# Self-attention: the placement of heads in the score tile and the order of the score matmuls

A Trainium2 kernel in raw Bass, reviewed for correctness before it was run.

## The reference

~~~python
import numpy as np
import jax
import jax.numpy as jnp
def _softmax(x, axis=-1):
    return jax.nn.softmax(x, axis=axis)
def _gelu(x):
    return jax.nn.gelu(x, approximate=True)
def _silu(x):
    return jax.nn.silu(x)
def _sigmoid(x):
    return jax.nn.sigmoid(x)
def _layernorm(x, axis=-1, eps=1e-05):
    m = jnp.mean(x, axis=axis, keepdims=True)
    v = jnp.var(x, axis=axis, keepdims=True)
    return (x - m) / jnp.sqrt(v + eps)
def _scatter_add(tgt, idx, src, axis=0):
    return tgt.at[idx].add(src)
def _segment_sum(src, seg, n):
    return jax.ops.segment_sum(src, seg, n)
kernel_name = 'mk_perceiver_d1_seqx_r2_2d3ca2'
def setup_inputs(seed: int=0):
    np.random.seed(seed)
    _w = jnp.asarray
    def _rec_inputs():
        import jax
        import jax.numpy as jnp
        _rk = jax.random.key(seed)
        x = -0.0002928 + 1 * jax.random.normal(jax.random.fold_in(_rk, 1), (64, 64, 512), jnp.float32)
        _lenS = 64 - jax.random.randint(jax.random.fold_in(_rk, 7), (64,), 0, max(1, 64 // 4) + 1, jnp.int32)
        _lenS2 = 512 - jax.random.randint(jax.random.fold_in(_rk, 8), (64,), 0, max(1, 512 // 4) + 1, jnp.int32)
        _ctx_1024P = jax.random.normal(jax.random.fold_in(_rk, 11), (64, 16, 512), jnp.float32)
        _ctx_1024c = jax.random.dirichlet(jax.random.fold_in(_rk, 511), 0.3 * jnp.ones((16,), jnp.float32), (64, 512))
        _ctx_1024t = jnp.einsum('bsk,bkd->bsd', _ctx_1024c, _ctx_1024P)
        _ctx_1024t = _ctx_1024t * jax.lax.rsqrt(jnp.mean(jnp.square(_ctx_1024t)) + 1e-12) * 0.953939
        ctx_1024 = -1.39393e-06 + 0.999914 * (_ctx_1024t + 0.3 * jax.random.normal(jax.random.fold_in(_rk, 611), (64, 512, 512), jnp.float32))
        _validS = jnp.arange(64)[None, :] < _lenS[:, None]
        _validS2 = jnp.arange(512)[None, :] < _lenS2[:, None]
        _causal = jnp.tril(jnp.ones((64, 64), dtype=bool))
        mask_1x1xSxS2_bk1 = jnp.broadcast_to(_validS2[0:1, None, None, :], (1, 1, 64, 512))
        return (x, ctx_1024, mask_1x1xSxS2_bk1)
    x, ctx_1024, mask_1x1xSxS2_bk1 = _rec_inputs()
    def _L0_xattn_setup():
        import jax, jax.numpy as jnp
        import numpy as np
        HEADS = 16
        D_MODEL = 512
        D_K = D_MODEL // HEADS
        B, S = (2, 1024)
        key = jax.random.key(seed)
        k = jax.random.split(key, 7)
        Q = jax.random.normal(k[0], (B, S, D_MODEL), dtype=jnp.float32)
        K = jax.random.normal(k[1], (B, S, D_MODEL), dtype=jnp.float32)
        V = jax.random.normal(k[2], (B, S, D_MODEL), dtype=jnp.float32)
        mask = jnp.triu(jnp.ones((S, S), dtype=bool), k=1)[None, None, :, :]
        scale = 1.0 / np.sqrt(D_MODEL)
        W_Q = jax.random.normal(k[3], (D_MODEL, D_MODEL), dtype=jnp.float32) * scale
        W_K = jax.random.normal(k[4], (D_MODEL, D_MODEL), dtype=jnp.float32) * scale
        W_V = jax.random.normal(k[5], (D_MODEL, D_MODEL), dtype=jnp.float32) * scale
        W_O = jax.random.normal(k[6], (D_MODEL, D_MODEL), dtype=jnp.float32) * scale
        return {'Q': Q, 'K': K, 'V': V, 'mask': mask, 'W_Q': W_Q, 'W_K': W_K, 'W_V': W_V, 'W_O': W_O}
    _L0_xattn_all = _L0_xattn_setup()
    _L0_xattn_in = {k: v for k, v in _L0_xattn_all.items() if k in ('W_Q', 'W_K', 'W_V', 'W_O')}
    del _L0_xattn_all
    def _L0_attn_setup():
        import jax, jax.numpy as jnp
        import numpy as np
        EMBED_DIM = 512
        NUM_HEADS = 16
        TOP_K = 64
        key = jax.random.key(seed)
        ks = jax.random.split(key, 9)
        B, S, E = (2, 1024, EMBED_DIM)
        sc = 1.0 / np.sqrt(E)
        inp = {'x': jax.random.normal(ks[0], (B, S, E), dtype=jnp.float32)}
        names = ['Wq', 'bq', 'Wk', 'bk', 'Wv', 'bv', 'Wo', 'bo']
        for i, n in enumerate(names):
            if n.startswith('W'):
                inp[n] = jax.random.normal(ks[i + 1], (E, E), dtype=jnp.float32) * sc
            else:
                inp[n] = jnp.zeros((E,), dtype=jnp.float32)
        return inp
    _L0_attn_all = _L0_attn_setup()
    _L0_attn_in = {k: v for k, v in _L0_attn_all.items() if k in ('Wq', 'bq', 'Wk', 'bk', 'Wv', 'bv', 'Wo', 'bo')}
    del _L0_attn_all
    def _L0_ffn_setup():
        import jax, jax.numpy as jnp
        import numpy as np
        EPS = 1e-05
        def _quantize(W):
            gamma = jnp.mean(jnp.abs(W))
            return jnp.clip(jnp.round(W / (gamma + EPS)), -1.0, 1.0)
        key = jax.random.key(seed)
        k_x, k_w1, k_b1, k_w2, k_b2 = jax.random.split(key, 5)
        n_embd = 512
        d_ff = 4 * n_embd
        B, S = (4, 2048)
        bound1 = 1.0 / np.sqrt(n_embd)
        bound2 = 1.0 / np.sqrt(d_ff)
        x = jax.random.normal(k_x, (B, S, n_embd), dtype=jnp.float32)
        W1 = jax.random.uniform(k_w1, (d_ff, n_embd), jnp.float32, -bound1, bound1)
        b1 = jax.random.uniform(k_b1, (d_ff,), jnp.float32, -bound1, bound1)
        W2 = jax.random.uniform(k_w2, (n_embd, d_ff), jnp.float32, -bound2, bound2)
        b2 = jax.random.uniform(k_b2, (n_embd,), jnp.float32, -bound2, bound2)
        return {'x': x, 'W1': W1, 'b1': b1, 'W2': W2, 'b2': b2}
    _L0_ffn_all = _L0_ffn_setup()
    _L0_ffn_in = {k: v for k, v in _L0_ffn_all.items() if k in ('W1', 'b1', 'W2', 'b2')}
    del _L0_ffn_all
    return {'x': x, 'ctx_1024': ctx_1024, 'mask_1x1xSxS2_bk1': mask_1x1xSxS2_bk1, 'L0_xattn_W_Q': _L0_xattn_in['W_Q'], 'L0_xattn_W_K': _L0_xattn_in['W_K'], 'L0_xattn_W_V': _L0_xattn_in['W_V'], 'L0_xattn_W_O': _L0_xattn_in['W_O'], 'L0_attn_Wq': _L0_attn_in['Wq'], 'L0_attn_bq': _L0_attn_in['bq'], 'L0_attn_Wk': _L0_attn_in['Wk'], 'L0_attn_bk': _L0_attn_in['bk'], 'L0_attn_Wv': _L0_attn_in['Wv'], 'L0_attn_bv': _L0_attn_in['bv'], 'L0_attn_Wo': _L0_attn_in['Wo'], 'L0_attn_bo': _L0_attn_in['bo'], 'L0_ffn_W1': _L0_ffn_in['W1'], 'L0_ffn_b1': _L0_ffn_in['b1'], 'L0_ffn_W2': _L0_ffn_in['W2'], 'L0_ffn_b2': _L0_ffn_in['b2']}
def reference(x, ctx_1024, mask_1x1xSxS2_bk1, L0_xattn_W_Q, L0_xattn_W_K, L0_xattn_W_V, L0_xattn_W_O, L0_attn_Wq, L0_attn_bq, L0_attn_Wk, L0_attn_bk, L0_attn_Wv, L0_attn_bv, L0_attn_Wo, L0_attn_bo, L0_ffn_W1, L0_ffn_b1, L0_ffn_W2, L0_ffn_b2):
    import jax
    import jax.numpy as jnp
    def _L0_xattn_ref(Q, K, V, mask, W_Q, W_K, W_V, W_O):
        import jax, jax.numpy as jnp
        import numpy as np
        HEADS = 16
        D_MODEL = 512
        D_K = D_MODEL // HEADS
        B, S = (2, 1024)
        q = Q @ W_Q.T
        k = K @ W_K.T
        v = V @ W_V.T
        def split(x):
            b, s, _ = x.shape
            return x.reshape(b, s, HEADS, D_K).transpose(0, 2, 1, 3)
        q, k, v = (split(q), split(k), split(v))
        e = jnp.einsum('bhqd,bhkd->bhqk', q, k) / jnp.sqrt(jnp.float32(D_K))
        e = jnp.where(mask, -jnp.inf, e)
        w = jax.nn.softmax(e, axis=-1)
        a = jnp.einsum('bhqk,bhkd->bhqd', w, v)
        b = a.shape[0]
        heads = a.transpose(0, 2, 1, 3).reshape(b, -1, D_MODEL)
        return heads @ W_O.T
    def _L0_attn_ref(x, Wq, bq, Wk, bk, Wv, bv, Wo, bo):
        import jax, jax.numpy as jnp
        import numpy as np
        EMBED_DIM = 512
        NUM_HEADS = 16
        TOP_K = 64
        B, S, E = x.shape
        H = NUM_HEADS
        D = E // H
        k = min(TOP_K, S)
        def proj(W, b):
            return (x @ W.T + b).reshape(B, S, H, D).transpose(0, 2, 1, 3)
        Q, K, V = (proj(Wq, bq), proj(Wk, bk), proj(Wv, bv))
        scores = jnp.einsum('bhqd,bhkd->bhqk', Q, K) / jnp.sqrt(jnp.float32(D))
        _, topi = jax.lax.top_k(scores, k)
        bb = jnp.arange(B)[:, None, None, None]
        hh = jnp.arange(H)[None, :, None, None]
        qq = jnp.arange(S)[None, None, :, None]
        sparse_mask = jnp.zeros_like(scores).at[bb, hh, qq, topi].set(1.0)
        attn = jax.nn.softmax(scores * sparse_mask, axis=-1)
        out = jnp.einsum('bhqk,bhkd->bhqd', attn, V)
        out = out.transpose(0, 2, 1, 3).reshape(B, S, E)
        return out @ Wo.T + bo
    def _L0_ffn_ref(x, W1, b1, W2, b2):
        import jax, jax.numpy as jnp
        import numpy as np
        EPS = 1e-05
        def _quantize(W):
            gamma = jnp.mean(jnp.abs(W))
            return jnp.clip(jnp.round(W / (gamma + EPS)), -1.0, 1.0)
        Wq1 = _quantize(W1)
        Wq2 = _quantize(W2)
        h = jax.nn.relu(jnp.einsum('bsd,fd->bsf', x, Wq1) + b1)
        out = jnp.einsum('bsf,df->bsd', h, Wq2) + b2
        return out
    x = x + _L0_xattn_ref(_layernorm(x, axis=-1), ctx_1024, ctx_1024, mask_1x1xSxS2_bk1, L0_xattn_W_Q, L0_xattn_W_K, L0_xattn_W_V, L0_xattn_W_O)
    x = x + _L0_attn_ref(_layernorm(x, axis=-1), L0_attn_Wq, L0_attn_bq, L0_attn_Wk, L0_attn_bk, L0_attn_Wv, L0_attn_bv, L0_attn_Wo, L0_attn_bo)
    x = x + _L0_ffn_ref(_layernorm(x, axis=-1), L0_ffn_W1, L0_ffn_b1, L0_ffn_W2, L0_ffn_b2)
    return x
_drawn_inputs = setup_inputs
def setup_inputs(seed=0):
    import zlib
    import numpy as np
    out = dict(_drawn_inputs(seed))
    spreads = {'L0_attn_bq': (0.0, 0.753),
     'L0_attn_bk': (0.0, 2.0),
     'L0_attn_bv': (0.0, 0.1),
     'L0_attn_bo': (0.0, 0.1)}
    factors = {'L0_ffn_b1': 44.529, 'L0_ffn_b2': 64.0}
    for name, (base, spread) in spreads.items():
        noise = np.random.default_rng([zlib.crc32(name.encode()), seed]).standard_normal(out[name].shape)
        drawn = base * np.exp(spread * noise) if base else spread * noise
        out[name] = jnp.asarray(drawn.astype(out[name].dtype))
    for name, factor in factors.items():
        out[name] = (out[name] * factor).astype(out[name].dtype)
    return out
~~~

## The kernel before

This version passed the check below.

Parts that the change does not touch are left out, as marked.

~~~python
from collections import namedtuple
from contextlib import ExitStack
import concourse.bass as bass
import concourse.mybir as mybir
F32 = mybir.dt.float32
F32R = mybir.dt.float32r
I32 = mybir.dt.int32
U8 = mybir.dt.uint8
ALU = mybir.AluOpType
ACT = mybir.ActivationFunctionType
AXIS = mybir.AxisListType
P = 128
BATCHES, SEQ, D, KEYS = 64, 64, 512, 512
HEADS = 16
DK = D // HEADS
DC = D // P
PAIRS = HEADS // 2
TOKENS = BATCHES * SEQ
FF = 4 * D
FC = FF // P
KEY_TILES = KEYS // P
SCORE_SCALE = float(DK) ** -0.5
MASKED = -1e30
LN_EPS = 1e-5
QUANT_EPS = 1e-5
Unit = namedtuple("Unit", "half off")
def later(u, n):
    return Unit(u.half, u.off + n)
def parity(u):
    return u.off % 2
def number(u):
    return u.half * 2 + u.off
def is_unit(u, n):
    return isinstance(u.half, int) and number(u) == n
def total(u, per_unit, k=0):
    return u.half * (2 * per_unit) + (per_unit * u.off + k)
def total_of_parity(u, per_unit, k=0):
    return u.half * per_unit + (per_unit * (u.off // 2) + k)
def wait(eng, sem, value):
    if not (isinstance(value, int) and value <= 0):
        eng.wait_ge(sem, value)
class Banks:
# ... lines 43 to 46 left out
    def before(self, u, name=None, kind="full"):
        if u is None:
            return self.prologue.index(name)
        fewer = self.per - len(self.uses["last_but_one"]) if kind == "last" else 0
        n = self.uses[kind].index(name) if name else 0
        return self.first + self.per * u.off - fewer + n
    def at(self, u, name, kind="full"):
        j = self.before(u, name, kind)
        earlier = (j + 1 - j % 2) // 2
        return j % 2, earlier if u is None else u.half * self.per + earlier
    def drained(self, bank, units=0):
        n = self.first
        if units:
            n += self.per * (units - 2) + len(self.uses["last_but_one"]) + len(self.uses["last"])
        return (n + 1 - bank) // 2
def run_steps(eng, units, step):
    step(Unit(0, 0), "full")
    step(Unit(0, 1), "full")
    with eng.Fori(1, units // 2 - 1) as half:
        step(Unit(half, 0), "full")
        step(Unit(half, 1), "full")
    step(Unit(units // 2 - 1, 0), "last_but_one")
    step(Unit(units // 2 - 1, 1), "last")
def build(nc, x, ctx, mask, w_cross, w_self, bq, bk, bv, bo, w1, b1, w2, b2,
          out):
    x1 = nc.dram_tensor("x1", (TOKENS, D), F32, kind="Internal").ap()
    x2 = nc.dram_tensor("x2", (TOKENS, D), F32, kind="Internal").ap()
    outer = ExitStack()
    with outer:
        def sem(name):
            return outer.enter_context(nc.semaphore(name))
        def sems(name):
            return [sem(f"{name}_{i}") for i in range(2)]
        def sb(stack, name, shape, dt=F32):
            return stack.enter_context(nc.sbuf_tensor(name, shape, dt))
        PJ = [outer.enter_context(nc.psum_tensor(f"project_{i}", [P, 512], F32)) for i in range(2)]
        S = outer.enter_context(nc.psum_tensor("scores", [P, 1024], F32))
        PT = outer.enter_context(nc.psum_tensor("probs_t_psum", [P, 1024], F32))
        PV = outer.enter_context(nc.psum_tensor("attended_t", [P, 2, 512], F32))
        YB = [S[:, 0:512], S[:, 512:1024], PT[:, 0:512], PT[:, 512:1024]]
        XB = [PV[:, 0, :], PV[:, 1, :]]
# ... lines 88 to 107 left out
        with ExitStack() as st:
            q_pad = sb(st, "q_pad", [P, DC, 2, 4, 2, SEQ])
            ck_t = sb(st, "cross_k_t", [P, 2, DC, 4, P])
            cx = sb(st, "cross_x", [P, 2, 2, D])
            cxn = sb(st, "cross_x_norm", [P, 2, D])
            cxt_hi = sb(st, "cross_xt_hi", [P, DC, 4 * SEQ], F32R)
            cxt_lo = sb(st, "cross_xt_lo", [P, DC, 4 * SEQ], F32R)
            c_sp = sb(st, "cross_scores_probs", [P, 2048])
            c_p = c_sp[:, 1024:2048]
# ... lines 117 to 137 left out
        with ExitStack() as st:
            sw_hi = sb(st, "self_w_hi", [P, 4, DC, D], F32R)
            sw_lo = sb(st, "self_w_lo", [P, 4, DC, D], F32R)
            sq_t = sb(st, "self_q_t", [P, 2, DC, 4, SEQ])
            sk_t = sb(st, "self_k_t", [P, 2, DC, 4, SEQ])
            sres = sb(st, "self_residual", [P, 2, 2, D])
            sv = sb(st, "self_v", [P, 2, 2, D])
# ... lines 145 to 147 left out
            bo_sb = sb(st, "bo_sb", [P, D])
            sxt_hi = sb(st, "self_xt_hi", [P, DC, 4 * SEQ], F32R)
            sxt_lo = sb(st, "self_xt_lo", [P, DC, 4 * SEQ], F32R)
            s_p = sb(st, "self_probs", [P, 1024])
            s_pt = sb(st, "self_probs_t", [P, 1024])
            sat_hi = sb(st, "self_at_hi", [P, DC, P], F32R)
            sat_lo = sb(st, "self_at_lo", [P, DC, P], F32R)
            f_scratch = sb(st, "ff_weight_scratch", [P, 512])
            s_stages = [sq_t[:].rearrange("p a c b s -> p (a c b s)"),
                        sk_t[:].rearrange("p a c b s -> p (a c b s)"),
                        sv[:].rearrange("p a t d -> p (a t d)"),
                        sres[:].rearrange("p a t d -> p (a t d)")]
# ... lines 160 to 207 left out
        C = Phase("cross")
# ... lines 209 to 211 left out
        G = Phase("self")
# ... lines 213 to 235 left out
        def split_products(e, out_ap, pairs, before_last=None):
            n = 0
            last = None
            for s_hi, s_lo, m_hi, m_lo in pairs:
                for a, b in ((s_hi, m_hi), (s_hi, m_lo), (s_lo, m_hi)):
                    if before_last and n == 3 * len(pairs) - 1:
                        before_last()
                    last = nc.tensor.matmul(out_ap, a, b, start=(n == 0),
                                            stop=(n == 3 * len(pairs) - 1))
                    n += 1
            return last
        W_ORDER = (1, 0, 2, 3)
        c_stages = [cv[:, 0].rearrange("p j d -> p (j d)"), cv[:, 1].rearrange("p j d -> p (j d)"),
# ... lines 249 to 276 left out
        def exponentials_of(e, ph, n, buf, groups, scores_in, probs):
            wait(e, ph.s_bias, n(1))
            width = 1024 // groups
            for g in range(groups):
                cols = slice(g * width, g * width + width)
                last = nc.scalar.activation(probs[:, cols], scores_in[:, cols], ACT.Exp,
                                            bias=exp_bias[:, buf, g:g + 1], scale=SCORE_SCALE,
# ... lines 284 to 295 left out
        S_UNITS, NT = TOKENS // (4 * SEQ), 2
# ... lines 297 to 316 left out
        class Cross:
            def __init__(self, kt):
                self.kt, self.b = kt, 4 // kt
                self.units = BATCHES // self.b
                self.tokens = self.b * SEQ
                self.nt = max(1, self.b // 2)
                self.tp = min(P, self.tokens)
# ... lines 324 to 336 left out
        def cross_sync(e, K):
# ... lines 338 to 346 left out
            def step(u, kind):
# ... lines 348 to 354 left out
                else:
                    bank, before = K.banks.at(later(u, -1), "V3", "last_but_one")
                    e.wait_ge(C.pj_free[bank], before + 1)
                    load_self_w(e, 2)
# ... lines 359 to 368 left out
                for t in range(K.nt):
                    bank, before = K.banks.at(u, f"O{t}", kind)
                    wait(e, C.pj_free[bank], before + 1)
                    e.dma_start(K.x1[number(u), t], cx[0:K.tp, parity(u), t, :]) \
# ... lines 373 to 385 left out
        def cross_pe(e, K):
            def begin(u, name, kind="full"):
                bank, before = K.banks.at(u, name, kind)
                wait(e, C.pj_free[bank], before)
                return bank
            def k_proj(u, v, m):
                bank = begin(u, f"K{m}")
                if m == 0:
                    wait(e, ctx_lo_ready, total(v, 1, 1))
                w = slice(m * P, m * P + P)
                split_products(e, PJ[bank][:], [
                    (cw_hi[:, 1, c, w], cw_lo[:, 1, c, w],
# ... lines 398 to 405 left out
            def x_transpose(u, v, t):
                bank = begin(u, f"X{t}")
                wait(e, C.xn, total(v, K.nt, t + 1))
                for c in range(DC):
                    last = nc.tensor.transpose(PJ[bank][:, c * P:c * P + P],
                                               cxn[:, t, c * P:c * P + P], ident[:])
                last.then_inc(C.pj_full[bank], 1)
            def q_proj(u, n):
                bank = begin(u, f"Q{n}")
                if n == 0:
                    for t in range(K.nt):
                        b, before = K.banks.at(u, f"X{t}")
                        wait(e, C.pj_free[b], before + 1)
                for i in range(2):
                    w = slice((2 * n + i) * P, (2 * n + i + 1) * P)
                    last = split_products(e, PJ[bank][:, 256 * i:256 * i + K.tokens], [
                        (cw_hi[:, 0, c, w], cw_lo[:, 0, c, w],
                         cxt_hi[:, c, 0:K.tokens], cxt_lo[:, c, 0:K.tokens]) for c in range(DC)])
                last.then_inc(C.pj_full[bank], 1)
            def scores(u, q):
                wait(e, C.s_free, total(u, 4, q))
                n = K.kt * P
                for i in range(PAIRS // K.kt):
                    pair = i if K.kt == 1 else q * (PAIRS // K.kt) + i
                    batch = q if K.kt == 1 else 0
                    keys = (ck_t[:, parity(u), pair // 2, q, :] if K.kt == 1 else
                            ck_t[:, parity(u), pair // 2, :, :].rearrange("p j k -> p (j k)"))
                    last = nc.tensor.matmul(
                        S[:, i * n:(i + 1) * n],
                        q_pad[:, pair // 2, pair % 2, batch, :, :].rearrange("p a s -> p (a s)"),
                        keys, start=True, stop=True)
                last.then_inc(C.s_full, 1)
            def transposes(u, q):
                wait(e, C.pt_ready, total(u, 4, q))
                wait(e, C.p_norm, total(u, 4, q + 1))
                for i in range(8):
                    last = nc.tensor.transpose(PT[:, i * P:i * P + P], c_p[:, i * P:i * P + P],
                                               ident[:])
                last.then_inc(C.pt_full, 1)
            def attend(u, q):
# ... lines 446 to 449 left out
                for i in range(HEADS // K.kt):
                    head = i if K.kt == 1 else q * (HEADS // K.kt) + i
                    rows = slice(DK * (head % 4), DK * (head % 4) + DK)
                    col = (head // 4) * K.tp + (SEQ * (q % 2) if K.kt == 1 else 0)
                    for k in range(K.kt):
                        at = ((i // 2) * K.kt + k) * P + SEQ * (head % 2)
                        last = nc.tensor.matmul(
                            PV[rows, t, col:col + SEQ],
                            cv[:, parity(u), q if K.kt == 1 else k, DK * head:DK * head + DK],
                            c_pt[:, at:at + SEQ], start=(k == 0), stop=(k == K.kt - 1))
                last.then_inc(C.pv_done, 1)
            def o_proj(u, t, kind):
# ... lines 462 to 466 left out
            def step(u, kind):
                more, ahead = kind != "last", kind == "full"
                v = later(u, 1)
                if is_unit(u, 0):
                    bank, before = K.banks.at(None, "Q1")
                else:
                    bank, before = K.banks.at(later(u, -1), "Q1",
                                              "last_but_one" if kind == "last" else "full")
                e.wait_ge(C.pj_free[bank], before + 1)
# ... lines 476 to 536 left out
        def cross_act(e, K):
            def full(u, name, kind="full"):
                bank, before = K.banks.at(u, name, kind)
                wait(e, C.pj_full[bank], before + 1)
                return bank
            def keys_out(u, v, m):
                bank = full(u, f"K{m}")
# ... lines 544 to 555 left out
            def queries_out(u, n):
                bank = full(u, f"Q{n}")
                chunks = PJ[bank][:].rearrange("p (i b s) -> p i b s", i=2, s=SEQ)
                for r in range(4):
                    rows = slice(DK * r, DK * r + DK)
                    last = nc.scalar.activation(
                        q_pad[rows, 2 * n:2 * n + 2, r // 2, 0:K.b, r % 2, :],
                        chunks[rows, :, 0:K.b, :], ACT.Copy)
                last.then_inc(C.pj_free[bank], 1)
            def exponentials(u, q):
                exponentials_of(e, C, lambda k: total(u, 4, q + k), q % 2, PAIRS // K.kt, c_s[q % 2],
                                c_p)
            def probs_t_out(u, q):
# ... lines 569 to 627 left out
        def cross_dve(e, K):
            def full(u, name, kind="full"):
                bank, before = K.banks.at(u, name, kind)
                wait(e, C.pj_full[bank], before + 1)
                return bank
            def ln_statistics(v):
                wait(e, C.x_in[parity(v)], total_of_parity(v, 16 * K.nt, 16 * K.nt))
# ... lines 635 to 659 left out
            def values_out(u, v, j):
                bank = full(u, f"V{j}")
                nc.vector.tensor_copy(cv[:, parity(v), j, :], PJ[bank][:]) \
                    .then_inc(C.pj_free[bank], 1)
            groups, n_keys = PAIRS // K.kt, K.kt * P
            def maxima(u, q):
                rows = lambda a: a[:].rearrange("p (g k) -> p g k", g=groups)
                wait(e, C.s_full, total(u, 4, q + 1))
                nc.vector.tensor_tensor(
                    rows(c_s[q % 2]), rows(S),
                    mask_bias[:, KEYS - n_keys:KEYS].unsqueeze(1).to_broadcast([P, groups, n_keys]),
                    ALU.add).then_inc(C.s_free, 1)
                wait(e, C.s_free, total(u, 4, q + 1))
                row_bias(e, C, lambda k: total(u, 4, q + k), q % 2, groups, rows(c_s[q % 2]))
            def divide(u, q):
                divide_by_sums(e, C, lambda k: total(u, 4, q + k), groups, c_p)
# ... lines 676 to 726 left out
                if ahead:
                    split_ctx(later(u, 2))
                if not more:
                    self_ln_statistics(e, Unit(0, 0))
                    e.wait_ge(G.stats, NT)
                    self_ln_normalise(e, Unit(0, 0))
                a_lo(u, K.nt - 1)
                if more:
                    values_out(u, v, 3)
                else:
                    self_w_lo(e, 2)
                    residual(u, K.nt - 1, kind)
            first = Unit(0, 0)
            split_ctx(first)
            ln_statistics(first)
            e.wait_ge(C.stats, K.nt)
            cross_w_lo(e, 1)
            e.wait_ge(pads_ready, 2)
            ln_normalise(first)
            cross_w_lo(e, 2)
            for t in range(K.nt):
                x_lo(None, first, t)
            values_out(None, first, 0)
            values_out(None, first, 1)
            cross_w_lo(e, 3)
            values_out(None, first, 2)
            values_out(None, first, 3)
            split_ctx(later(first, 1))
            e.wait_ge(w_lo_ready, 4)
            run_steps(e, K.units, step)
        def rstd_of(e, agg, eps, done, v, per, rows):
            for t in range(per):
                wait(e, agg, total(v, per, t + 1))
                e.tensor_tensor(var_eps[0:rows, t, :], mean_var[0:rows, t, 1:2], ln_eps[0:rows, :],
                                ALU.add).then_inc(eps, 1)
                wait(e, eps, total(v, per, t + 1))
                e.tensor_tensor(rstd[0:rows, t, :], var_eps[0:rows, t, :], minus_half[0:rows, :],
                                ALU.pow).then_inc(done, 1)
        def cross_pool(e, K):
            def step(u, kind):
                more, ahead = kind != "last", kind == "full"
                if more:
                    rstd_of(e, C.agg, C.eps, C.rstd, later(u, 1), K.nt, K.tp)
            rstd_of(e, C.agg, C.eps, C.rstd, Unit(0, 0), K.nt, K.tp)
            run_steps(e, K.units, step)
        F_UNITS, FT, LEAD = TOKENS // (4 * P), 4, 2
        f_x2 = x2.rearrange("(u t p) d -> u t p d", t=FT, p=P)
        f_out = out.rearrange("(u t p) d -> u t p d", t=FT, p=P)
        W_SUMS = PV[:, 0, 0:2]
        flat_q = [t[:].rearrange("p a b -> p (a b)").rearrange("p (k n) -> p k n", n=512)
                  for t in (w1_q, w2_q)]
        def ff_ln_statistics(e, v):
            wait(e, fx_in[parity(v)], total_of_parity(v, 16 * FT, 16 * FT))
            for t in range(FT):
                nc.vector.bn_stats(stats[:, t, :], fx[:, parity(v), t, :]).then_inc(f_stats, 1)
        def ff_ln_aggregate(e):
            for t in range(FT):
                nc.vector.bn_aggr(mean_var[:, t, :], stats[:, t, :]).then_inc(f_agg, 1)
        def ff_ln_normalise(e, v, t):
            wait(e, f_rstd, total(v, FT, t + 1))
            wait(e, xb_full, total(v, FT, t - 1))
            nc.vector.tensor_scalar(fxn[:, t % 2, :], fx[:, parity(v), t, :],
                                    mean_var[:, t, 0:1], rstd[:, t, :],
                                    ALU.subtract, ALU.mult).then_inc(f_xn, 1)
        def ff_x_transpose(e, v, t):
            wait(e, xb_free, total(v, FT, t - 1))
            wait(e, f_xn, total(v, FT, t + 1))
            for c in range(DC):
                last = nc.tensor.transpose(XB[t % 2][:, c * P:c * P + P],
                                           fxn[:, t % 2, c * P:c * P + P], ident[:])
            last.then_inc(xb_full, 1)
        def ff_x_hi(e, v, t):
            wait(e, xb_full, total(v, FT, t + 1))
            nc.scalar.activation(fxt_hi[parity(v)][:, :, t * P:t * P + P],
                                 XB[t % 2].rearrange("p (c s) -> p c s", c=DC),
                                 ACT.Copy).then_inc(fxt_hi_ready, 1)
        def ff_x_lo(e, v, t):
            wait(e, fxt_hi_ready, total(v, FT, t + 1))
            nc.vector.tensor_tensor(fxt_lo[parity(v)][:, :, t * P:t * P + P],
                                    XB[t % 2].rearrange("p (c s) -> p c s", c=DC),
                                    fxt_hi[parity(v)][:, :, t * P:t * P + P].bitcast(F32),
                                    ALU.subtract).then_inc(xb_free, 1)
        LAST_TILE, ALL_TILES = Cross(1), Cross(KEY_TILES)
        block = outer.enter_context(nc.Block())
        s_full_uses = ["Q0", "Q1", "K0", "K1", "V0", "V1", "X0", "O0", "X1", "O1"]
        SB = Banks(["X0", "X1", "Q0", "Q1", "K0", "K1", "V0", "V1", "Y0", "Y1"], s_full_uses,
                   [n for n in s_full_uses if n[0] != "X"], [n for n in s_full_uses if n[0] == "O"])
        by_batch = lambda a: a[:].rearrange("p c (b s) -> p b c s", s=SEQ)
        s_attended_t = lambda t: (PV[:, :, 256 * t:256 * t + 256]
                                  .rearrange("p b (c s) -> p b c s", s=SEQ))
        SLOT = [(pair % 2) * 4 + pair // 2 for pair in range(PAIRS)]
        def self_sync(e):
            def step(u, kind):
                if kind == "full":
                    load_self_x(e, later(u, 2))
                elif kind == "last":
                    bank, before = SB.at(later(u, -1), "V1", "last_but_one")
                    wait(e, G.pj_free[bank], before + 1)
                    for i in range(2):
                        e.wait_ge(G.stored[i], 16 * NT * (S_UNITS // 2 - 1))
                    e.dma_start(b2_sb[:], b2.unsqueeze(0).to_broadcast([P, D])) \
                        .then_inc(ff_bias_in, 16)
                    for n in range(2):
                        for t in range(FT):
                            e.dma_start(fx[:, n, t, :], f_x2[n, t]).then_inc(fx_in[n], 16)
                if not is_unit(u, 0):
                    store(later(u, -1), 1, "last_but_one" if kind == "last" else "full")
                store(u, 0, kind)
                if kind == "last":
                    store(u, 1, kind)
            def store(u, t, kind):
                bank, before = SB.at(u, f"O{t}", kind)
                wait(e, G.pj_free[bank], before + 1)
                e.dma_start(s_x2[number(u), t], sres[:, parity(u), t, :]) \
                    .then_inc(G.stored[parity(u)], 16)
            for n, src in enumerate((w1, w2)):
                e.dma_start(w_raw[:, n].rearrange("p k n -> p (k n)"), src).then_inc(fw_in[n], 16)
            run_steps(e, S_UNITS, step)
            for i in range(2):
                e.wait_ge(G.stored[i], 16 * NT * S_UNITS // 2)
        def self_pe(e):
            def begin(u, name, kind="full"):
                bank, before = SB.at(u, name, kind)
                wait(e, G.pj_free[bank], before)
                return bank
            def x_transpose(u, v, t, name=None):
                bank = begin(u, name or f"X{t}")
                wait(e, G.xn, total(v, NT, t + 1))
                for c in range(DC):
                    last = nc.tensor.transpose(PJ[bank][:, c * P:c * P + P],
                                               sxn[:, t, c * P:c * P + P], ident[:])
                last.then_inc(G.pj_full[bank], 1)
            def qk_proj(u, name, w, kind="full", before_last=None):
                bank = begin(u, name, kind)
                n = int(name[1])
                for i in range(2):
                    cols = slice((2 * n + i) * P, (2 * n + i + 1) * P)
                    last = split_products(e, PJ[bank][:, 256 * i:256 * i + 256], [
                        (sw_hi[:, w, c, cols], sw_lo[:, w, c, cols], sxt_hi[:, c, :], sxt_lo[:, c, :])
                        for c in range(DC)], before_last if i else None)
                last.then_inc(G.pj_full[bank], 1)
            def v_proj(u, t, kind="full", before_last=None):
                bank = begin(u, f"V{t}", kind)
                rows = slice(t * P, t * P + P)
                split_products(e, PJ[bank][:], [
                    (sxt_hi[:, c, rows], sxt_lo[:, c, rows], sw_hi[:, 2, c, :], sw_lo[:, 2, c, :])
                    for c in range(DC)], before_last).then_inc(G.pj_full[bank], 1)
            def scores(u, t):
                wait(e, G.p_ready, total(u, NT, t))
                for r in (0, 2, 1, 3):
                    rows, half = slice(DK * r, DK * r + DK), SEQ * (r % 2)
                    for c in range(DC):
                        slot = SLOT[2 * c + r // 2]
                        for b in range(2):
                            col = slot * P + b * SEQ
                            last = nc.tensor.matmul(S[half:half + SEQ, col:col + SEQ],
                                                    sq_t[rows, parity(u), c, 2 * t + b, :],
                                                    sk_t[rows, parity(u), c, 2 * t + b, :],
                                                    start=True, stop=True)
                last.then_inc(G.s_full, 1)
            def transposes(u, t):
                wait(e, G.pt_ready, total(u, NT, t))
                wait(e, G.p_norm, total(u, NT, t + 1))
                for i in range(8):
                    last = nc.tensor.transpose(PT[:, i * P:i * P + P], s_p[:, i * P:i * P + P],
                                               ident[:])
                last.then_inc(G.pt_full, 1)
            def attend_waits(u, t):
                wait(e, G.at_lo, total(u, NT, t - 1))
                wait(e, G.pt_ready, total(u, NT, t + 1))
            def attend(u, t):
                for b in range(2):
                    keys = slice(SEQ * b, SEQ * b + SEQ)
                    for head in range(HEADS):
                        rows = slice(DK * (head % 4), DK * (head % 4) + DK)
                        col = (t * DC + head // 4) * SEQ
                        at = SLOT[head // 2] * P + SEQ * (head % 2)
                        last = nc.tensor.matmul(
                            PV[rows, b, col:col + SEQ],
                            sv[keys, parity(u), t, DK * head:DK * head + DK],
                            s_pt[keys, at:at + SEQ], start=True, stop=True)
                last.then_inc(G.pv_done, 1)
            def o_proj(u, t, kind):
                bank = begin(u, f"O{t}", kind)
                wait(e, G.at_lo, total(u, NT, t + 1))
                split_products(e, PJ[bank][:], [
                    (sat_hi[:, c, :], sat_lo[:, c, :], sw_hi[:, 3, c, :], sw_lo[:, 3, c, :])
                    for c in range(DC)]).then_inc(G.pj_full[bank], 1)
            def step(u, kind):
                more = kind != "last"
                scores(u, 0)
                if is_unit(u, 0):
                    e.wait_ge(sw_lo_ready, 4)
                    for bank in range(2):
                        e.wait_ge(G.pj_free[bank], SB.drained(bank))
                else:
                    o_proj(later(u, -1), 1, "last_but_one" if kind == "last" else "full")
                if more:
                    qk_proj(u, "Q0", 0, kind)
                    qk_proj(u, "Q1", 0, kind)
                scores(u, 1)
                transposes(u, 0)
                if more:
                    qk_proj(u, "K0", 1, kind, lambda: attend_waits(u, 0))
                else:
                    attend_waits(u, 0)
                attend(u, 0)
                if more:
                    qk_proj(u, "K1", 1, kind)
                    v_proj(u, 0, kind)
                transposes(u, 1)
                if more:
                    v_proj(u, 1, kind, lambda: attend_waits(u, 1))
                    if kind == "full":
                        x_transpose(u, later(u, 2), 0)
                    attend(u, 1)
                    o_proj(u, 0, kind)
                    if kind == "full":
                        x_transpose(u, later(u, 2), 1)
                else:
                    o_proj(u, 0, kind)
                    attend_waits(u, 1)
                    attend(u, 1)
                if is_unit(u, 1):
                    e.wait_ge(fw_abs, 1)
                    nc.tensor.matmul(W_SUMS, ones[:], abs_total[:], start=True, stop=True) \
                        .then_inc(fw_total, 1)
                    e.wait_ge(fw_thresh, 1)
                if kind == "last":
                    e.wait_ge(G.at_lo, NT * S_UNITS)
                    for t in range(2):
                        ff_x_transpose(e, Unit(0, 0), t)
                    o_proj(u, 1, kind)
            for t in range(NT):
                x_transpose(None, Unit(0, 0), t)
            e.wait_ge(sw_lo_ready, 3)
            for bank in range(2):
                e.wait_ge(G.pj_free[bank], 1)
            for n in range(2):
                qk_proj(None, f"Q{n}", 0)
            for n in range(2):
                qk_proj(None, f"K{n}", 1)
            for t in range(NT):
                v_proj(None, t)
            for t in range(NT):
                x_transpose(None, Unit(0, 1), t, f"Y{t}")
            run_steps(e, S_UNITS, step)
        def self_act(e):
            def full(u, name, kind="full"):
                bank, before = SB.at(u, name, kind)
                wait(e, G.pj_full[bank], before + 1)
                return bank
            def x_hi(u, v, t, name=None):
                bank = full(u, name or f"X{t}")
                nc.scalar.activation(sxt_hi[:, :, t * P:t * P + P],
                                     PJ[bank][:].rearrange("p (c s) -> p c s", c=DC),
                                     ACT.Copy).then_inc(G.xt_hi, 1)
            def a_hi(u, kind):
                full(u, "O0", kind)
                wait(e, G.pv_done, total(u, NT, NT))
                nc.scalar.activation(by_batch(sat_hi), s_attended_t(1), ACT.Copy) \
                    .then_inc(G.at_hi, 1)
            def qk_out(u, v, name, kind="full"):
                bank = full(u, name, kind)
                n = int(name[1])
                dst, bias = (sq_t, bq_sb) if name[0] == "Q" else (sk_t, bk_sb)
                for i in range(2):
                    last = nc.scalar.activation(
# ... lines 995 to 1004 left out
            def magnitudes(u, first, last):
                if not (is_unit(u, 0) or is_unit(u, 1)):
                    return
                w = u.off
                if first == 0:
# ... lines 1010 to 1050 left out
        def self_dve(e):
            def full(u, name, kind="full"):
                bank, before = SB.at(u, name, kind)
                wait(e, G.pj_full[bank], before + 1)
                return bank
            def x_lo(u, v, t, name=None):
                bank = full(u, name or f"X{t}")
# ... lines 1058 to 1070 left out
            def keys_out(u, v, kind="full"):
                bank = full(u, "K1", kind)
                for i in range(2):
                    last = nc.vector.tensor_scalar(
                        sk_t[:, parity(v), 2 + i, :, :].rearrange("p b s -> p (b s)"),
                        PJ[bank][:, 256 * i:256 * i + 256], bk_sb[:, 2 + i:3 + i], None, ALU.add)
                last.then_inc(G.pj_free[bank], 1)
# ... lines 1078 to 1106 left out
            def step(u, kind):
# ... lines 1108 to 1134 left out
                if kind == "full":
                    x_lo(u, w, 0)
                if kind == "full" and not (isinstance(u.half, int)):
                    ternary(number(u) - 2, lambda n: total(u, 2, n - 4))
                if kind == "last_but_one":
# ... lines 1140 to 1210 left out
        def ff_pe(e):
            def hidden(v, m):
                wait(e, h_relu, total(v, FC, m - 1))
                if m == 0:
                    wait(e, xb_free, total(v, FT, FT))
                cols = slice(m * P, m * P + P)
                for c in range(DC):
                    for x_t in (fxt_hi, fxt_lo):
                        last = nc.tensor.matmul(PJ[m % 2][:], w1_q[:, c, cols],
                                                x_t[parity(v)][:, c, :],
                                                start=(c == 0 and x_t is fxt_hi),
                                                stop=(c == DC - 1 and x_t is fxt_lo))
                last.then_inc(h_full, 1)
            def contract(u, m):
                wait(e, h_lo_ready, total(u, FC, m + 1))
                for t in range(FT):
                    if m == 0:
                        wait(e, y_new[t], total(u, 1))
                    rows = slice(t * P, t * P + P)
                    nc.tensor.matmul(YB[t], h_hi[:, m % 4, rows], w2_q[:, m, :],
                                     start=(m == 0), stop=False)
                    last = nc.tensor.matmul(YB[t], h_lo[:, m % 4, rows], w2_q[:, m, :],
                                            start=False, stop=(m == FC - 1))
                    if m == FC - 1:
# ... lines 1235 to 1249 left out
            e.wait_ge(fw_ready, 2 * FC)
            bank, before = SB.at(Unit(S_UNITS // 2 - 1, 1), "O1", "last")
            e.wait_ge(G.pj_free[bank], before + 1)
            for m in range(LEAD):
# ... lines 1254 to 1341 left out
        def _(e):
            m = mask.rearrange("a b s k -> (a b s) k")
            for half in range(2):
                e.dma_start(mask_u8[SEQ * half:SEQ * half + SEQ, :], m).then_inc(mask_in, 16)
            load_cross_w(e, 0)
            choose(e, cross_sync)
# ... lines 1348 to 1370 left out
        def _(e):
# ... lines 1372 to 1394 left out
            ff_dve(e)
        @block.tensor
        def _(e):
            e.wait_ge(const_ready, 5)
            e.wait_ge(mask_step, 2)
            nc.tensor.matmul(S[0:1, 0:2], counts[:, 1:2], ones[:, 0:2], start=True, stop=True) \
                .then_inc(mask_counted, 1)
            e.wait_ge(flag_ready, 1)
# ... lines 1403 to 1405 left out
def tiled(w):
    import numpy as np
    t = np.ascontiguousarray(w.T)
    return np.ascontiguousarray(t.reshape(t.shape[0] // 128, 128, t.shape[1]).transpose(1, 0, 2)) \
        .reshape(128, -1)
def kernel(x, ctx_1024, mask_1x1xSxS2_bk1, L0_xattn_W_Q, L0_xattn_W_K, L0_xattn_W_V, L0_xattn_W_O,
# ... lines 1412 to 1437 left out
    args = [nc.dram_tensor(f"in_{n}", v.shape, mybir.dt.from_np(v.dtype), kind="ExternalInput").ap()
            for n, v in arrays.items()]
    out = nc.dram_tensor("out", (TOKENS, D), F32, kind="ExternalOutput").ap()
    build(nc, *args, out)
    result = run_bass_kernel_spmd(nc, [{f"in_{n}": v for n, v in arrays.items()}], core_ids=[0])
    return np.asarray(result.results[0]["out"]).reshape(BATCHES, SEQ, D)
~~~

## The change

The change moves the sixteen heads to new places in the self-attention score tile, so that both 64-partition halves of `S` are fed from the same 32-row strip of the PE array. Consecutive matmuls then use two column tiles at once. `SCORE_ORDER` also interleaves the even strips, which write the first PSUM bank, with the odd strips, which write the second, so that row strips overlap while two strips that share a bank stay apart in time. `attend` finds each head's transposed probabilities through the same `self_place` function.

~~~diff
--- before.py
+++ after.py
@@ -813,9 +813,14 @@
                    [n for n in s_full_uses if n[0] != "X"], [n for n in s_full_uses if n[0] == "O"])
         by_batch = lambda a: a[:].rearrange("p c (b s) -> p b c s", s=SEQ)
         s_attended_t = lambda t: (PV[:, :, 256 * t:256 * t + 256]
                                   .rearrange("p b (c s) -> p b c s", s=SEQ))
-        SLOT = [(pair % 2) * 4 + pair // 2 for pair in range(PAIRS)]
+        def self_place(head):
+            c, r = divmod(head, 4)
+            return (r % 2) * 4 + (r // 2) * 2 + c // 2, c % 2
+        EVEN, ODD = [[(r, cc, b) for r in rows for cc in range(2) for b in range(2)]
+                     for rows in ((0, 2), (1, 3))]
+        SCORE_ORDER = [*EVEN[0:3], ODD[0], EVEN[3], *ODD[1:4], *EVEN[4:7], ODD[4], EVEN[7], *ODD[5:8]]
         def self_sync(e):
             def step(u, kind):
                 if kind == "full":
                     load_self_x(e, later(u, 2))
@@ -872,18 +877,18 @@
                     (sxt_hi[:, c, rows], sxt_lo[:, c, rows], sw_hi[:, 2, c, :], sw_lo[:, 2, c, :])
                     for c in range(DC)], before_last).then_inc(G.pj_full[bank], 1)
             def scores(u, t):
                 wait(e, G.p_ready, total(u, NT, t))
-                for r in (0, 2, 1, 3):
-                    rows, half = slice(DK * r, DK * r + DK), SEQ * (r % 2)
-                    for c in range(DC):
-                        slot = SLOT[2 * c + r // 2]
-                        for b in range(2):
-                            col = slot * P + b * SEQ
-                            last = nc.tensor.matmul(S[half:half + SEQ, col:col + SEQ],
-                                                    sq_t[rows, parity(u), c, 2 * t + b, :],
-                                                    sk_t[rows, parity(u), c, 2 * t + b, :],
-                                                    start=True, stop=True)
+                for r, cc, b in SCORE_ORDER:
+                    rows = slice(DK * r, DK * r + DK)
+                    for half in range(2):
+                        c = 2 * cc + half
+                        slot, _ = self_place(4 * c + r)
+                        col = slot * P + b * SEQ
+                        last = nc.tensor.matmul(S[SEQ * half:SEQ * half + SEQ, col:col + SEQ],
+                                                sq_t[rows, parity(u), c, 2 * t + b, :],
+                                                sk_t[rows, parity(u), c, 2 * t + b, :],
+                                                start=True, stop=True)
                 last.then_inc(G.s_full, 1)
             def transposes(u, t):
                 wait(e, G.pt_ready, total(u, NT, t))
                 wait(e, G.p_norm, total(u, NT, t + 1))
@@ -899,9 +904,10 @@
                     keys = slice(SEQ * b, SEQ * b + SEQ)
                     for head in range(HEADS):
                         rows = slice(DK * (head % 4), DK * (head % 4) + DK)
                         col = (t * DC + head // 4) * SEQ
-                        at = SLOT[head // 2] * P + SEQ * (head % 2)
+                        slot, half = self_place(head)
+                        at = slot * P + SEQ * half
                         last = nc.tensor.matmul(
                             PV[rows, b, col:col + SEQ],
                             sv[keys, parity(u), t, DK * head:DK * head + DK],
                             s_pt[keys, at:at + SEQ], start=True, stop=True)
~~~

## The check

The check is the build for the chip, then a run in the instruction-level simulator with its race detector on. The run must end, and the outputs must be finite and agree with the reference within bounds. The ways it can end:

A. it passes
B. a data race: two accesses to the same memory (SBUF, PSUM or DRAM) that nothing orders, a PSUM bank conflict among them
C. a semaphore race: a wait that different increments can meet, or an increment or clear that is not ordered with a wait and can change what the wait sees
D. deadlock or hang: instructions wait on each other for ever, whether the build finds the cycle, the simulator stops, or the run times out
E. NaN or inf turns up in an output or on the way
F. wrong values: finite, but they differ from the reference by more than the check allows
G. a read of memory that was never written or still holds another tile's data, or an access out of bounds
H. the build refuses the kernel: no space, an operand or instruction that the hardware rules do not allow, or a check of the builder such as low-precision accumulation
I. the chip stops the program with an error

## The review, before the run

**Row strips against PSUM banks: least trust.** The old layout gave every bank × half of `S` a single row strip. Strips r=0 and r=2 owned the lower halves of banks 0 and 1, and r=1 and r=3 the upper halves. Now `(r % 2) * 4 + (r // 2) * 2 + c // 2` puts r=0 in slots 0–1, r=2 in slots 2–3, r=1 in slots 4–5 and r=3 in slots 6–7. A bank holds four slots, so r=0 and r=2 share bank 0 in both halves, and r=1 and r=3 share bank 1. The Trainium skill's PSUM page says that two row tiles writing one bank × quadrant together raise a collision, and no semaphore stands between them here. Only `SCORE_ORDER` separates them.

Expanded, the order is E0 E1 E2 O0 E3 O1 O2 O3 E4 E5 E6 O4 E7 O5 O6 O7. Each entry is two matmuls, one per half. E0–E3 are r=0, E4–E7 are r=2, O0–O3 are r=1 and O4–O7 are r=3.
- Bank 0 changes strip from E3 to E4, with O1, O2 and O3 (six matmuls) between.
- O1, O2 and O3 use one strip and the same two column tiles, so they stream one after another.
- The Trainium skill's TensorE page has matmuls starting and ending in program order. E3 therefore ends no later than O1, O2 follows O1, and E4 cannot start before O3 starts. That leaves the whole of O2 as margin.
- Bank 1 changes strip from O3 to O4, with E4, E5 and E6 between. The same argument holds.

Overlapping neighbours such as E2/O0, E3/O1, O3/E4 and E6/O4 are in different banks. The remaining risk is a detector that accepts only a semaphore between two row strips of one bank.

**Column tiles.** The inner `for half in range(2)` writes partitions 0–63 and then 64–127 of one bank from one strip. `attend` already does the like, with four column tiles from one row tile into one bank.

**Coverage.** `EVEN` and `ODD` hold eight triples each, and the slices use indices 0–7 of both exactly once. That is 16 entries × 2 halves = 32 matmuls for 16 heads × 2 batches. The highest column is 7·128 + 64 + 64 = 1024, so all of `S` is written and nothing lies beyond it.

**Layout through the transpose.** Scores put head 4c+r at partition 64·(c%2)+query and column slot·128+64·b+key, where `c = 2 * cc + half`. Transposing each 128-wide block gives partition 64·b+key and column slot·128+64·half+query. `attend` reads `s_pt[keys, at:at + SEQ]` with `at = slot * P + SEQ * half` from the same `self_place(head)`. For head 6, c=1 and r=2 give slot 2, half 1. Scores reach it at r=2, cc=0, half=1, also slot 2. The two agree.

**Softmax.** A row's 128-column block still holds one head with its two batches, and every 64 columns are one head and one batch. Group-wise maxima and sums are only permuted. The self softmax code is not shown, but nothing suggests that it depends on head order. TOP_K equals the 64 keys, so no selection depends on position either.

**Semaphores.** `wait(e, G.p_ready, total(u, NT, t))` still guards reuse of `S`. One `G.s_full` increment still sits on the last matmul issued, and completion in program order covers the earlier ones. The old code relied on the same rule. No count changes on any trip of `run_steps`, so no new hang or semaphore race appears.

**PSUM flags.** Every score matmul has `start=True, stop=True`. No accumulation is open when a neighbour clears the bank's bits.

**Operands and names.** Stationary and moving both start at partition 32r, and outputs start at 0 or 64, as before. Both visible uses of `SLOT` are replaced. A leftover use in the hidden lines would fail at the build, but those engines work on whole blocks and have no evident need of it. Arithmetic and dtypes are unchanged.

Chances: A 0.70, B 0.17, C 0.01, D 0.02, E 0.01, F 0.03, G 0.01, H 0.03, I 0.02.

Forecast: A

## The result

The version failed with a data race.

~~~text
PsumBankConflict: PSUM bank conflict (core 0): PE WRITE(scores) and the earlier PE WRITE(scores) both use PSUM bank 2, partitions 0-31, and nothing orders them: the earlier instruction is PE instruction #5010 and engine PE is only synchronized with PE instructions through #4993. PSUM collision: two Tensor Engine matmuls from different row tiles (stationary operands at SBUF partitions 0 and 64, tiling mode 32x64) write the same PSUM bank quadrant (partitions 0-63 and 0-63) without ordering. The PE array runs different row tiles of one tiling mode concurrently; on trn2 this is NRT error 1004 (PSUM_COLLISION) at 4 or more fp32 columns per matmul and silently wrong sums at 1-2 columns. Order the two with a semaphore wait, or put them on different banks. (neuron-cc's scheduler fences such pairs, in a pass concourse does not run; Tile serializes the accesses to each PSUM bank.)
Prior Instruction I-9217 :  PE Matmult out=[dt.float32@scores_set+192:[[1024, 64], [1, 64]]] in=[dt.float32@self_k_t_set+576:[[2048, 32], [1, 64]], dt.float32@self_q_t_set+576:[[2048, 32], [1, 64]]] start_tensor_calc=True stop_tensor_calc=True tile_size=(32, 64) tile_position=(0, 0) 
Current Instruction I-9225 :  PE Matmult out=[dt.float32@scores_set+256:[[1024, 64], [1, 64]]] in=[dt.float32@self_k_t_set+131072:[[2048, 32], [1, 64]], dt.float32@self_q_t_set+131072:[[2048, 32], [1, 64]]] start_tensor_calc=True stop_tensor_calc=True tile_size=(32, 64) tile_position=(64, 0) 
~~~

## The repair

A later version passed the same check. Against the failing version:

~~~diff
--- before.py
+++ after.py
@@ -808,24 +808,19 @@
                                     ALU.subtract).then_inc(xb_free, 1)
         LAST_TILE, ALL_TILES = Cross(1), Cross(KEY_TILES)
         block = outer.enter_context(nc.Block())
         s_full_uses = ["Q0", "Q1", "K0", "K1", "V0", "V1", "X0", "O0", "X1", "O1"]
         SB = Banks(["X0", "X1", "Q0", "Q1", "K0", "K1", "V0", "V1", "Y0", "Y1"], s_full_uses,
                    [n for n in s_full_uses if n[0] != "X"], [n for n in s_full_uses if n[0] == "O"])
         by_batch = lambda a: a[:].rearrange("p c (b s) -> p b c s", s=SEQ)
         s_attended_t = lambda t: (PV[:, :, 256 * t:256 * t + 256]
                                   .rearrange("p b (c s) -> p b c s", s=SEQ))
-        def self_place(head):
-            c, r = divmod(head, 4)
-            return (r % 2) * 4 + (r // 2) * 2 + c // 2, c % 2
-        EVEN, ODD = [[(r, cc, b) for r in rows for cc in range(2) for b in range(2)]
-                     for rows in ((0, 2), (1, 3))]
-        SCORE_ORDER = [*EVEN[0:3], ODD[0], EVEN[3], *ODD[1:4], *EVEN[4:7], ODD[4], EVEN[7], *ODD[5:8]]
+        SLOT = [(pair % 2) * 4 + pair // 2 for pair in range(PAIRS)]
         def self_sync(e):
             def step(u, kind):
                 if kind == "full":
                     load_self_x(e, later(u, 2))
                 elif kind == "last":
                     bank, before = SB.at(later(u, -1), "V1", "last_but_one")
                     wait(e, G.pj_free[bank], before + 1)
                     for i in range(2):
                         e.wait_ge(G.stored[i], 16 * NT * (S_UNITS // 2 - 1))
@@ -872,47 +867,45 @@
                 last.then_inc(G.pj_full[bank], 1)
             def v_proj(u, t, kind="full", before_last=None):
                 bank = begin(u, f"V{t}", kind)
                 rows = slice(t * P, t * P + P)
                 split_products(e, PJ[bank][:], [
                     (sxt_hi[:, c, rows], sxt_lo[:, c, rows], sw_hi[:, 2, c, :], sw_lo[:, 2, c, :])
                     for c in range(DC)], before_last).then_inc(G.pj_full[bank], 1)
             def scores(u, t):
                 wait(e, G.p_ready, total(u, NT, t))
-                for r, cc, b in SCORE_ORDER:
-                    rows = slice(DK * r, DK * r + DK)
-                    for half in range(2):
-                        c = 2 * cc + half
-                        slot, _ = self_place(4 * c + r)
-                        col = slot * P + b * SEQ
-                        last = nc.tensor.matmul(S[SEQ * half:SEQ * half + SEQ, col:col + SEQ],
-                                                sq_t[rows, parity(u), c, 2 * t + b, :],
-                                                sk_t[rows, parity(u), c, 2 * t + b, :],
-                                                start=True, stop=True)
+                for c in range(DC):
+                    for b in range(2):
+                        for r in range(4):
+                            rows, half = slice(DK * r, DK * r + DK), SEQ * (r % 2)
+                            col = SLOT[2 * c + r // 2] * P + b * SEQ
+                            last = nc.tensor.matmul(S[half:half + SEQ, col:col + SEQ],
+                                                    sq_t[rows, parity(u), c, 2 * t + b, :],
+                                                    sk_t[rows, parity(u), c, 2 * t + b, :],
+                                                    start=True, stop=True)
                 last.then_inc(G.s_full, 1)
             def transposes(u, t):
                 wait(e, G.pt_ready, total(u, NT, t))
                 wait(e, G.p_norm, total(u, NT, t + 1))
                 for i in range(8):
                     last = nc.tensor.transpose(PT[:, i * P:i * P + P], s_p[:, i * P:i * P + P],
                                                ident[:])
                 last.then_inc(G.pt_full, 1)
             def attend_waits(u, t):
                 wait(e, G.at_lo, total(u, NT, t - 1))
                 wait(e, G.pt_ready, total(u, NT, t + 1))
             def attend(u, t):
                 for b in range(2):
                     keys = slice(SEQ * b, SEQ * b + SEQ)
                     for head in range(HEADS):
                         rows = slice(DK * (head % 4), DK * (head % 4) + DK)
                         col = (t * DC + head // 4) * SEQ
-                        slot, half = self_place(head)
-                        at = slot * P + SEQ * half
+                        at = SLOT[head // 2] * P + SEQ * (head % 2)
                         last = nc.tensor.matmul(
                             PV[rows, b, col:col + SEQ],
                             sv[keys, parity(u), t, DK * head:DK * head + DK],
                             s_pt[keys, at:at + SEQ], start=True, stop=True)
                 last.then_inc(G.pv_done, 1)
             def o_proj(u, t, kind):
                 bank = begin(u, f"O{t}", kind)
                 wait(e, G.at_lo, total(u, NT, t + 1))
                 split_products(e, PJ[bank][:], [
~~~

## Why

**The fault.** The new placement lets two row strips of the PE array write the same PSUM bank and partitions, and only issue order separates them. The cause is the slot formula `return (r % 2) * 4 + (r // 2) * 2 + c // 2, c % 2`. Strip r=0 gets slots 0–1, r=2 slots 2–3, r=1 slots 4–5 and r=3 slots 6–7. Four slots of 128 fp32 columns make one 512-column bank. So r=0 and r=2 share the first bank of `S`, and r=1 and r=3 share the second. The inner `for half in range(2)` sends every strip to both partition halves, so the sharing holds in all four quadrants.

**The two instructions.** The prior one writes `scores_set+192`, which is slot 1 with b=1. That is r=0, cc=1, b=1, half=0, or E3's first matmul. Its key offset 576 is c=2 (2 × 256) plus batch index 1 (64), which agrees.

The current one writes `scores_set+256`, slot 2 with b=0. That is r=2, cc=0, b=0, half=0, or E4's first matmul. Its offset 131072 is 64 × 2048, partition 64 of the same tensor. The message gives the same: tile positions (0, 0) and (64, 0), mode 32x64. "PSUM bank 2" fits the first bank of `S`, since `PJ` takes two banks before it.

**The order of events.** `SCORE_ORDER` expands to E0 E1 E2 O0 E3 O1 O2 O3 E4 and so on, with two matmuls per entry. Counting from zero within one `scores` call, E3's first matmul is number 8 and E4's is number 16. That matches the gap from I-9217 to I-9225.

No wait stands inside the loop. The only one in `scores` comes before it, and `then_inc` comes after it. The tool therefore finds PE synchronised only through #4993 while E3's matmul is #5010. E4 is the first r=2 entry, hence the first matmul in the call that can meet this conflict. The seven matmuls between the two reported ones (E3's second and the six of O1, O2 and O3) do not count as ordering for the checker.

**The repair.** These lines remove the fault:
- `SLOT = [(pair % 2) * 4 + pair // 2 for pair in range(PAIRS)]`, used as `SLOT[2 * c + r // 2]`, gives slot `(r // 2) * 4 + c`. Strips 0 and 1 use the first bank, 2 and 3 the second.
- `half = SEQ * (r % 2)` puts strips 0 and 2 on partitions 0–63, and strips 1 and 3 on 64–127.

Each bank × half then has one strip, and neighbouring matmuls of different strips never share a bank × quadrant. This cures the sharing rather than hiding it from the checker.

The new loop order `c`, `b`, `r` does not remove the race. The version before the change used the same places with strips outermost, in the order (0, 2, 1, 3), and passed. The `at` line in `attend` only keeps the reader on the restored layout.

**Not settled.** The message shows one pair. By the same arithmetic the upper half, and O3 against O4 in the other bank, have the same fault, but no run shows it. A semaphore wait at each change of strip is the tool's other suggestion; with this layout it is not run.

## On a chip

Not settled: the Trainium skill's PSUM page says two row tiles writing one bank × quadrant at once raise error 1004 at four or more fp32 columns, and these write 64, so an overlap would do harm. Whether E3 and E4 overlap with six matmuls between them was not run; the TensorE page's in-order start and end makes it less likely but does not rule it out.

## The review in hindsight

The review found the right place, expanded the order correctly and named the very pair, E3 and E4. It then closed the suspicion with "That leaves the whole of O2 as margin" and kept B at 0.17.

Two things were assumed there. The first is that a timing argument counts as ordering. The check asks whether anything orders two accesses to a bank. The review itself wrote "no semaphore stands between them here" and set "a detector that accepts only a semaphore" aside as residual risk.

The second is the step from matmuls ending in program order to writes that do not overlap. It rests on "O2 follows O1", but the Trainium skill's TensorE page says one matmul's drain overlaps the next one's fill, so a later start does not prove that an earlier write has ended.

The code showed the problem before any run. The old layout gave each bank × half one strip, as the review noted. `attend` keeps the same property: `PV[rows, b, col:col + SEQ]` with `keys` taken from `b` gives each bank one row tile. The change dropped it for the score matmuls, with no wait in exchange. The PSUM page also quotes AWS that software must ensure the synchronisation between row tiles. The other checks, on coverage, the transpose layout and the counts, were not contradicted.

## What to carry to other kernels

When matmuls of one tiling mode use different row strips of the PE array, tabulate strip against bank × quadrant for every output, and treat any cell that two strips reach with no semaphore wait or explicit drain between them as a fault. Distance in the instruction stream is not ordering: the race detector reported two matmuls eight apart on one engine. When a change moves outputs within PSUM, look first for what the old placement kept apart.
